# A change to a kernel

A Trainium2 kernel in raw Bass. Each change is traced through the code before it is run; then its result is given, and at the end why.

## The reference

~~~python
import numpy as np
import jax
import jax.numpy as jnp
def _softmax(x, axis=-1):
    return jax.nn.softmax(x, axis=axis)
def _gelu(x):
    return jax.nn.gelu(x, approximate=True)
def _silu(x):
    return jax.nn.silu(x)
def _sigmoid(x):
    return jax.nn.sigmoid(x)
def _layernorm(x, axis=-1, eps=1e-05):
    m = jnp.mean(x, axis=axis, keepdims=True)
    v = jnp.var(x, axis=axis, keepdims=True)
    return (x - m) / jnp.sqrt(v + eps)
def _scatter_add(tgt, idx, src, axis=0):
    return tgt.at[idx].add(src)
def _segment_sum(src, seg, n):
    return jax.ops.segment_sum(src, seg, n)
kernel_name = 'mk_cond_resid_d1_seqx_r2_b8e4bc'
def setup_inputs(seed: int=0):
    np.random.seed(seed)
    _w = jnp.asarray
    def _rec_inputs():
        import jax
        import jax.numpy as jnp
        _rk = jax.random.key(seed)
        x = 7.22e-05 + 1 * jax.random.normal(jax.random.fold_in(_rk, 1), (128, 128, 512), jnp.float32)
        _lenS = 128 - jax.random.randint(jax.random.fold_in(_rk, 7), (128,), 0, max(1, 128 // 4) + 1, jnp.int32)
        _lenS2 = 128 - jax.random.randint(jax.random.fold_in(_rk, 8), (128,), 0, max(1, 128 // 4) + 1, jnp.int32)
        cond_8 = jax.random.uniform(jax.random.fold_in(_rk, 11), (128, 8), jnp.float32, 0.0, 0.999837)
        return (x, cond_8)
    x, cond_8 = _rec_inputs()
    def _L0_cond_setup():
        import jax, jax.numpy as jnp
        import numpy as np
        key = jax.random.key(seed)
        k1, k2, k3, k4, k5 = jax.random.split(key, 5)
        B, N, T, O, G = (32, 128, 512, 512, 8)
        x = jax.random.normal(k1, (B, N, T), dtype=jnp.float32)
        y = jax.random.uniform(k2, (B, G), dtype=jnp.float32)
        weight = jax.random.normal(k3, (G, O, T), dtype=jnp.float32) * (1.0 / np.sqrt(T))
        mask = jax.random.uniform(k4, (O, T), dtype=jnp.float32)
        bias = jax.random.normal(k5, (O,), dtype=jnp.float32)
        return {'x': x, 'y': y, 'weight': weight, 'mask': mask, 'bias': bias}
    _L0_cond_all = _L0_cond_setup()
    _L0_cond_in = {k: v for k, v in _L0_cond_all.items() if k in ('weight', 'mask', 'bias')}
    del _L0_cond_all
    return {'x': x, 'cond_8': cond_8, 'L0_cond_weight': _L0_cond_in['weight'], 'L0_cond_mask': _L0_cond_in['mask'], 'L0_cond_bias': _L0_cond_in['bias']}
def reference(x, cond_8, L0_cond_weight, L0_cond_mask, L0_cond_bias):
    import jax
    import jax.numpy as jnp
    def _L0_cond_ref(x, y, weight, mask, bias):
        import jax, jax.numpy as jnp
        import numpy as np
        masked_w = weight * mask[None, :, :]
        w_bot = jnp.einsum('bg,got->bot', y, masked_w)
        return jnp.einsum('bnt,bot->bno', x, w_bot) + bias
    x = x + _L0_cond_ref(x, cond_8, L0_cond_weight, L0_cond_mask, L0_cond_bias)
    return x
_drawn_inputs = setup_inputs
def setup_inputs(seed=0):
    import zlib
    import numpy as np
    out = dict(_drawn_inputs(seed))
    spreads = {}
    factors = {}
    for name, (base, spread) in spreads.items():
        noise = np.random.default_rng([zlib.crc32(name.encode()), seed]).standard_normal(out[name].shape)
        drawn = base * np.exp(spread * noise) if base else spread * noise
        out[name] = jnp.asarray(drawn.astype(out[name].dtype))
    for name, factor in factors.items():
        out[name] = (out[name] * factor).astype(out[name].dtype)
    return out
~~~

## The kernel

This version passes the check below.

~~~python
import concourse.bass as bass
from concourse import mybir
from contextlib import ExitStack
P = 128
NB, NN, NT, NO, NG = 128, 128, 512, 512, 8
W = 32
SL = 256
SLICES = NO // SL
WINDOWS = NB // W
KT = NT // P
UNITS = WINDOWS * SLICES
GB = 2
GROUPS = W // GB
STEPS = UNITS * GROUPS
CO = 16
CS = SL // CO
BURSTS = UNITS * CS
TR = 32
TO = TR // NG
TILES = P // TR
BANK = 512
BANKS = 8
assert CS == GROUPS
XRING = 10
MASKN = 2
OUTB = 6
WARM = 7
HALF = CS // 2
EARLY = GROUPS // 2
PIECES = [(0, _g, 0, HALF) for _g in range(EARLY)] + [(0, _g, HALF, CS) for _g in range(EARLY)]
PIECES += [(0, _g, 0, CS) for _g in range(EARLY, GROUPS)]
PIECES += [(_u, _g, 0, CS) for _u in range(1, UNITS) for _g in range(GROUPS)]
LAST = len(PIECES) - 1
DONE_WITH = {(_u, _g): _m for _m, (_u, _g, _, _) in enumerate(PIECES)}
def bursts_before(m):
    if m < EARLY:
        return {2: (8, 9), 4: (10, 11), 6: (12, 13), 7: (14, 15)}.get(m, ())
    n = m - EARLY
    if n == 0:
        return (CS,)
    return () if n % 2 else tuple(b for b in (n + CS - 1, n + CS) if b < BURSTS)
AHEAD = {1, 3, 5, 7, 8, 10, 12, 14}
OWN_X = 2 * EARLY + GROUPS - EARLY
X_LEAD = 4
TAKEN = [(_b, _j) for _b in range(HALF) for _j in range(TILES)]
for _m in range(LAST + 1):
    TAKEN += [(_b, _j) for _b in bursts_before(_m) for _j in range(TILES)] + [(_m, None)]
TAKEN.append((LAST + 1, None))
BANK_OF = {_key: _i for _i, _key in enumerate(TAKEN)}
def on_vector(b, j):
    return j == 3 or j == 1 and b >= BY_VECTOR
def parts_of(b):
    if b % CS < CS - 1 and b != HALF - 1:
        return tuple((j, 0, GROUPS) for j in range(TILES))
    return tuple((j, at, at + GROUPS // 2) for at in (0, GROUPS // 2) for j in range(TILES))
BY_VECTOR = 2
DONE, _count = {}, [0, 0]
for _b in range(BURSTS):
    for _j, _, _g in parts_of(_b):
        _count[on_vector(_b, _j)] += 1
        DONE[_b, _j, _g] = _count[on_vector(_b, _j)]
LAST_UNIT = (WINDOWS - 1) * GROUPS
LOAD_W_AT = {LAST_UNIT - GROUPS + 14 + _c: _c for _c in range(0, CS, 2)}
def cond_resid_kernel(nc: bass.Bass, x, xn, w, mask, bias, yblk, eye, out):
    fp32 = mybir.dt.float32
    bf16 = mybir.dt.bfloat16
    ALU = mybir.AluOpType
    ACT = mybir.ActivationFunctionType
    ctx = ExitStack()
    with ctx:
        def sb(name, shape, dt):
            return ctx.enter_context(nc.sbuf_tensor(name, shape, dt))
        def sem(name):
            return ctx.enter_context(nc.semaphore(name))
        wbot = sb("wbot", [P, CS * GROUPS * KT * GB * CO], fp32)
        sums = wbot[:, :].rearrange("p (i q k h o) -> p i q k h o", i=CS, q=GROUPS, k=KT, h=GB)
        wm = sb("wm", [P, CS, NT], fp32)
        xs = sb("xs", [P, XRING, GB, KT, NN], fp32)
        staged = sb("staged", [P, OUTB, BANK], fp32)
        mask_sb = sb("mask_sb", [P, MASKN, NT], fp32)
        bias_sb = sb("bias_sb", [P, NO], fp32)
        y_sb = sb("y_sb", [P, WINDOWS, W * TO], fp32)
        eye_sb = sb("eye_sb", [P, P // CO + 1, P], bf16)
        ones_sb = eye_sb[:, P // CO, :]
        first_mask = xs[:, 2:2 + CS // 2, :, :, :].rearrange("p a b k n -> p (a b) (k n)")
        zeros = staged[:, 0, :].bitcast(bf16)
        ps = [ctx.enter_context(nc.psum_tensor(f"ps{i}", [P, BANK], fp32)) for i in range(BANKS)]
        s_zeros = sem("s_zeros")
        s_y = sem("s_y")
        s_y_rest = sem("s_y_rest")
        s_blank = sem("s_blank")
        s_eye = sem("s_eye")
        s_bias = sem("s_bias")
        s_w = [sem(f"s_w{i}") for i in range(CS)]
        s_mask = [sem(f"s_mask{i}") for i in range(CS)]
        s_mul_v = sem("s_mul_v")
        s_mul_p = sem("s_mul_p")
        s_x = [sem(f"s_x{i}") for i in range(XRING)]
        s_xn = [sem(f"s_xn{i}") for i in range(OUTB)]
        s_xb = sem("s_xb")
        s_s1 = sem("s_s1")
        s_ev_v = sem("s_ev_v")
        s_ev_a = sem("s_ev_a")
        s_s2 = sem("s_s2")
        s_o = sem("s_o")
        s_out = [sem(f"s_out{i}") for i in range(OUTB)]
        block = ctx.enter_context(nc.Block())
        def tile_ready(eng, b, j):
            eng.wait_ge(s_s1, b * TILES + j + 1)
            if b >= CS:
                u, c = divmod(b, CS)
                eng.wait_ge(s_s2, DONE_WITH[u - 1, c] + 1)
        def tile_place(b, j, first, end):
            u, c = divmod(b, CS)
            o = slice(j * TO, (j + 1) * TO)
            if u % 2:
                return sums[:, first:end, c, :, :, o].rearrange("p g k h o -> p (k h) g o")
            return sums[:, c, first:end, :, :, o].rearrange("p g k h o -> p (k h) g o")
        def tile_sums(b, j, first, end):
            return ps[BANK_OF[b, j] % BANKS][:, :].rearrange("p (a g o) -> p a g o", g=GROUPS, o=TO)[:, :, first:end, :]
        def tile_evicted(eng, b, j, end):
            eng.wait_ge(s_ev_v if on_vector(b, j) else s_ev_a, DONE[b, j, end])
        def masked(eng, s, c):
            if s == 0 and c < BY_VECTOR:
                eng.wait_ge(s_mul_v, c + 1)
            else:
                eng.wait_ge(s_mul_p, s * CS + c + 1 - BY_VECTOR)
        def multiply_mask(eng, s, c):
            lead = LEAD[c] if s == 0 else c - c % 2
            eng.wait_ge(s_w[lead], 16 * (s + 1))
            eng.wait_ge(s_mask[lead], 16 * (s + 1))
            by = first_mask[:, c, :] if s == 0 else mask_sb[:, c % MASKN, :]
            return eng.tensor_tensor(wm[:, c, :], wm[:, c, :], by, ALU.mult)
        def rows_of(array, m):
            u, g, c, end = PIECES[m]
            return array[u * GROUPS + g, :, c * CO * GB:end * CO * GB]
        def staged_of(m):
            u, g, c, end = PIECES[m]
            return staged[:, m % OUTB, 0:(end - c) * CO * GB]
        def stored(eng, m):
            eng.wait_ge(s_out[m % OUTB], 16 * (m // OUTB + 1))
        @block.sync
        def _(eng):
            def load_w(s, c, count):
                if s:
                    eng.wait_ge(s_s1, ((WINDOWS * s - 1) * CS + c + count) * TILES)
                eng.dma_start(wm[:, c:c + count, :], w[s, :, c:c + count, :]).then_inc(s_w[c], 16)
                if s:
                    if c >= MASKN:
                        masked(eng, s, c - 1)
                    eng.dma_start(mask_sb[:, 0:count, :], mask[s, :, c:c + count, :]).then_inc(s_mask[c], 16)
                elif c:
                    eng.dma_start(first_mask[:, c:c + count, :], mask[s, :, c:c + count, :]).then_inc(s_mask[c], 16)
            def load_x(n):
                if n >= XRING:
                    eng.wait_ge(s_s2, DONE_WITH[divmod(n - XRING, GROUPS)] + 1)
                elif n >= 2:
                    masked(eng, 0, n * 2 - 3)
                u, g = divmod(n, GROUPS)
                eng.dma_start(xs[:, n % XRING, :, :, :], x[u % WINDOWS * GROUPS + g]).then_inc(s_x[n % XRING], 16)
            def load_xn(m):
                stored(eng, m - OUTB)
                eng.dma_start(staged_of(m), rows_of(xn, m)).then_inc(s_xn[m % OUTB], 16)
            for c in range(HALF):
                load_w(0, c, 1)
            load_x(0)
            load_x(1)
            load_w(0, 8, 2)
            load_x(2)
            load_x(3)
            load_w(0, 10, 2)
            load_x(4)
            load_x(5)
            load_w(0, 12, 2)
            load_x(6)
            load_w(0, 14, 2)
            for n in range(7, XRING):
                load_x(n)
            for n in range(XRING, STEPS):
                load_x(n)
                if n in LOAD_W_AT:
                    load_w(1, LOAD_W_AT[n], 2)
                m = DONE_WITH[divmod(n - XRING, GROUPS)] + X_LEAD
                if m >= OWN_X:
                    load_xn(m)
            for m in range(DONE_WITH[divmod(STEPS - 1 - XRING, GROUPS)] + X_LEAD + 1, LAST + 1):
                load_xn(m)
        @block.scalar
        def _(eng):
            def evict(b):
                for j, first, end in parts_of(b):
                    if not on_vector(b, j):
                        tile_ready(eng, b, j)
                        eng.activation(tile_place(b, j, first, end), tile_sums(b, j, first, end),
                                       ACT.Copy).then_inc(s_ev_a, 1)
            def store_out(m):
                eng.wait_ge(s_o, m + 1)
                eng.dma_start(rows_of(out, m), staged_of(m)).then_inc(s_out[m % OUTB], 16)
            def store_last():
                for h in range(GB):
                    eng.wait_ge(s_o, LAST + h + 1)
                    eng.dma_start(out[STEPS - 1, :, h * SL:(h + 1) * SL],
                                  staged[:, LAST % OUTB, h * SL:(h + 1) * SL]).then_inc(s_out[LAST % OUTB], 16)
            eng.dma_start(y_sb[:, 0, :], yblk[0]).then_inc(s_y, 16)
            eng.dma_start(first_mask[:, 0, :], mask[0, :, 0, :]).then_inc(s_mask[0], 16)
            eng.wait_ge(s_blank, 1)
            for j in range(TILES):
                eng.dma_start(eye_sb[j * TR:j * TR + TO, :, :].rearrange("p v t -> p (v t)").bitcast(fp32),
                              eye[j]).then_inc(s_eye, 16)
            for b in range(HALF):
                evict(b)
                if b == HALF - 2:
                    eng.dma_start(bias_sb[:, :], bass.AP(tensor=bias.tensor, offset=bias.offset,
                                                         ap=[[0, P], [1, NO]])).then_inc(s_bias, 16)
            kept = 0
            for m in range(LAST + 1):
                if m == 5:
                    eng.dma_start(y_sb[:, 1:WINDOWS, :],
                                  yblk[1:WINDOWS].rearrange("w p c -> p w c")).then_inc(s_y_rest, 16)
                for i, b in enumerate(bursts_before(m)):
                    evict(b)
                    if i == 0:
                        for t in range(kept, m):
                            store_out(t)
                        kept = m
                if m - kept >= 2:
                    for t in range(kept, m):
                        store_out(t)
                    kept = m
            for t in range(kept, LAST):
                store_out(t)
            store_last()
            for i in range(OUTB):
                count = len(range(i, LAST + 1, OUTB)) + (GB - 1 if i == LAST % OUTB else 0)
                eng.wait_ge(s_out[i], 16 * count)
        @block.gpsimd
        def _(eng):
            eng.memset(eye_sb[:, :, :].rearrange("p v t -> p (v t)").bitcast(fp32), 0.0).then_inc(s_blank, 1)
            for s in range(SLICES):
                for c in range(CS):
                    if s or c >= BY_VECTOR:
                        multiply_mask(eng, s, c).then_inc(s_mul_p, 1)
        @block.vector
        def _(eng):
            def evict(b):
                for j, first, end in parts_of(b):
                    if on_vector(b, j):
                        tile_ready(eng, b, j)
                        eng.tensor_copy(tile_place(b, j, first, end), tile_sums(b, j, first, end)).then_inc(s_ev_v, 1)
            def bias_of(m):
                u, g, c, end = PIECES[m]
                o = u // WINDOWS * SL + c * CO
                width = (end - c) * CO
                return bias_sb[:, o:o + width].unsqueeze(1).to_broadcast([P, GB, width])
            def by_batch(at):
                return at.rearrange("p (b o) -> p b o", b=GB)
            def add_bias_to_x(m):
                slot = m % OUTB
                eng.wait_ge(s_xn[slot], 16 * len(range(m, OWN_X - 1, -OUTB)))
                eng.tensor_tensor(by_batch(staged_of(m)), by_batch(staged_of(m)), bias_of(m), ALU.add).then_inc(s_xb, 1)
            def add_sums(m):
                if m == 0:
                    eng.wait_ge(s_bias, 16)
                if m >= OWN_X:
                    eng.wait_ge(s_xb, m - OWN_X + 1)
                elif m >= OUTB:
                    stored(eng, m - OUTB)
                if m < LAST:
                    eng.wait_ge(s_s2, m + 1)
                    at = by_batch(staged_of(m))
                    total = ps[BANK_OF[m, None] % BANKS][:, 0:staged_of(m).shape[1]]
                    eng.tensor_tensor(at, by_batch(total), at if m >= OWN_X else bias_of(m), ALU.add).then_inc(s_o, 1)
                    return
                for h in range(GB):
                    at = staged_of(m)[:, h * SL:(h + 1) * SL]
                    eng.wait_ge(s_s2, m + h + 1)
                    eng.tensor_tensor(at, ps[BANK_OF[m + h, None] % BANKS][:, 0:SL], at, ALU.add).then_inc(s_o, 1)
            eng.memset(staged[:, 0, :], 0.0).then_inc(s_zeros, 1)
            for c in range(BY_VECTOR):
                multiply_mask(eng, 0, c).then_inc(s_mul_v, 1)
            for b in range(HALF):
                evict(b)
            for m in range(LAST + 1):
                for b in bursts_before(m):
                    evict(b)
                if OWN_X <= m + 2 <= LAST:
                    add_bias_to_x(m + 2)
                add_sums(m)
        @block.tensor
        def _(eng):
            def room(key):
                i = BANK_OF[key]
                if i >= BANKS:
                    b, j = TAKEN[i - BANKS]
                    if j is None:
                        eng.wait_ge(s_o, b + 1)
                    else:
                        tile_evicted(eng, b, j, GROUPS)
                return ps[i % BANKS]
            def burst(b):
                u, c = divmod(b, CS)
                s, win = divmod(u, WINDOWS)
                own = s * SL // P + c * CO // P
                rows = [slice(j * TR, (j + 1) * TR) for j in range(TILES)]
                bank = [ps[BANK_OF[b, j] % BANKS] for j in range(TILES)]
                ahead, behind = b in AHEAD, u == 0 and b not in AHEAD
                others = [k for k in range(KT) if k != own]
                def add_x():
                    if b == 0:
                        eng.wait_ge(s_eye, 16 * TILES)
                    for j in range(TILES):
                        if ahead:
                            room((b, j))
                        ins = eng.matmul(bank[j][:, own * P:(own + 1) * P], eye_sb[rows[j], c % (P // CO), :],
                                         ones_sb[rows[j], :], start=ahead, stop=behind)
                        if behind:
                            ins.then_inc(s_s1, 1)
                if b == 0:
                    eng.wait_ge(s_y, 16)
                if b == CS:
                    eng.wait_ge(s_y_rest, 16)
                if win == 0:
                    masked(eng, s, c)
                if ahead:
                    add_x()
                for k in [own] + others if ahead else others + [own]:
                    for j in range(TILES):
                        if not ahead and k == others[0]:
                            room((b, j))
                        ins = eng.matmul(bank[j][:, k * P:(k + 1) * P], wm[rows[j], c, k * P:(k + 1) * P],
                                         y_sb[rows[j], win, :], start=not (ahead and k == own),
                                         stop=not (behind and k == own))
                        if not behind and k == (others[-1] if ahead else own):
                            ins.then_inc(s_s1, 1)
                if behind:
                    add_x()
            def piece(m):
                u, g, c, end = PIECES[m]
                n = u * GROUPS + g
                width = (end - c) * CO
                eng.wait_ge(s_x[n % XRING], 16 * (n // XRING + 1))
                if g in (0, EARLY):
                    for j in range(TILES):
                        tile_evicted(eng, u * CS + end - 1, j, g + EARLY)
                bank = room((m, None))
                for h in range(GB):
                    if m == LAST and h:
                        bank = room((m + h, None))
                    at_h = 0 if m == LAST else h * width
                    for k in range(KT):
                        at = sums[:, g, c:end, k, h, :] if u % 2 else sums[:, c:end, g, k, h, :]
                        ins = eng.matmul(bank[:, at_h:at_h + width], xs[:, n % XRING, h, k, :], at,
                                         start=(k == 0), stop=(k == KT - 1))
                    if m == LAST or h == GB - 1:
                        ins.then_inc(s_s2, 1)
            eng.wait_ge(s_zeros, 1)
            for _ in range(WARM):
                eng.matmul(ps[BANKS - 1][:, :], zeros[:, 0:P], zeros[:, 0:BANK], start=True, stop=True)
            for b in range(HALF):
                burst(b)
            for m in range(LAST + 1):
                for b in bursts_before(m):
                    burst(b)
                piece(m)
LEAD = {_c: _c if _c < HALF else _c - _c % 2 for _c in range(CS)}
def kernel(x, cond_8, L0_cond_weight, L0_cond_mask, L0_cond_bias):
    import numpy as np
    import concourse.bacc as bacc
    from concourse.bass_utils import run_bass_kernel_spmd
    fp32 = mybir.dt.float32
    nc = bacc.Bacc("TRN2", target_bir_lowering=False, num_devices=1, dynamic_dma_scratch_size=64)
    y = np.asarray(cond_8).T
    a = {
        "x": np.asarray(x).reshape(NB // GB, GB, NN, KT, P).transpose(0, 4, 1, 3, 2),
        "xn": np.asarray(x).reshape(NB // GB, GB, NN, SLICES, SL).transpose(3, 0, 2, 1, 4).reshape(STEPS, NN, GB * SL),
        "w": np.asarray(L0_cond_weight).reshape(NG, SLICES, CS, CO, NT).transpose(1, 3, 0, 2, 4)
        .reshape(SLICES, P, CS, NT),
        "mask": np.broadcast_to(np.asarray(L0_cond_mask).reshape(SLICES, CS, CO, 1, NT).transpose(0, 2, 3, 1, 4),
                                (SLICES, CO, NG, CS, NT)).reshape(SLICES, P, CS, NT),
        "bias": np.asarray(L0_cond_bias),
    }
    blocks = np.zeros((WINDOWS, CO, NG, GB, GROUPS, TO), y.dtype)
    for o in range(CO):
        blocks[:, o, :, :, :, o % TO] = y.reshape(NG, WINDOWS, GROUPS, GB).transpose(1, 0, 3, 2)
    a["yblk"] = blocks.reshape(WINDOWS, P, W * TO)
    eye = np.zeros((TILES, TO, P // CO + 1, P), np.uint16)
    for j in range(TILES):
        for o in range(TO):
            eye[j, o, P // CO, o::TO] = 0x3F80
            for v in range(P // CO):
                eye[j, o, v, v * CO + j * TO + o] = 0x3F80
    a["eye"] = eye.reshape(TILES, TO, (P // CO + 1) * P).view(np.float32)
    arrays, aps = {}, {}
    for name, v in a.items():
        arrays[f"in_{name}"] = v = np.ascontiguousarray(v)
        aps[name] = nc.dram_tensor(f"in_{name}", v.shape, mybir.dt.from_np(v.dtype), kind="ExternalInput").ap()
    out = nc.dram_tensor("out", (STEPS, NN, GB * SL), fp32, kind="ExternalOutput").ap()
    cond_resid_kernel(nc, aps["x"], aps["xn"], aps["w"], aps["mask"], aps["bias"], aps["yblk"], aps["eye"], out)
    r = run_bass_kernel_spmd(nc, [arrays], core_ids=[0])
    got = r.results[0]["out"].reshape(SLICES, NB // GB, NN, GB, SL)
    full = np.ascontiguousarray(got.transpose(1, 3, 2, 0, 4)).reshape(NB, NN, NO)
    first = got[0, :EARLY].reshape(EARLY, NN, 2, GB, SL // 2).transpose(0, 3, 1, 2, 4)
    full[:EARLY * GB, :, :SL] = first.reshape(EARLY * GB, NN, SL)
    return full
~~~

## The check

Each version is built for the chip and then run in the instruction-level simulator with its race detector on. The run must end, and the outputs must be finite and agree with the reference within bounds. A version can fail by a data race, a semaphore race, a deadlock, NaN or inf, wrong values, a read of memory that it has not written, or a refusal by the build. The simulator fills memory that was never written with NaN and refuses most reads of bytes that still belong to an earlier tile.

## Change 1, to the kernel above

~~~diff
--- before.py
+++ after.py
@@ -39,7 +39,7 @@
     if n == 0:
         return (CS,)
     return () if n % 2 else tuple(b for b in (n + CS - 1, n + CS) if b < BURSTS)
-AHEAD = {1, 3, 5, 7, 8, 10, 12, 14}
+AHEAD = {7, 8, 10, 12, 14}
 OWN_X = 2 * EARLY + GROUPS - EARLY
 X_LEAD = 4
 TAKEN = [(_b, _j) for _b in range(HALF) for _j in range(TILES)]
@@ -47,13 +47,16 @@
     TAKEN += [(_b, _j) for _b in bursts_before(_m) for _j in range(TILES)] + [(_m, None)]
 TAKEN.append((LAST + 1, None))
 BANK_OF = {_key: _i for _i, _key in enumerate(TAKEN)}
+BARE = (0, 2, 4)
+MASKED = tuple(_c for _c in range(CS) if _c not in BARE)
 def on_vector(b, j):
-    return j == 3 or j == 1 and b >= BY_VECTOR
+    if b < BARE[-1] + 2:
+        return b in BARE
+    return j % 2 == 1
 def parts_of(b):
     if b % CS < CS - 1 and b != HALF - 1:
         return tuple((j, 0, GROUPS) for j in range(TILES))
     return tuple((j, at, at + GROUPS // 2) for at in (0, GROUPS // 2) for j in range(TILES))
-BY_VECTOR = 2
 DONE, _count = {}, [0, 0]
 for _b in range(BURSTS):
     for _j, _, _g in parts_of(_b):
@@ -61,7 +64,7 @@
         DONE[_b, _j, _g] = _count[on_vector(_b, _j)]
 LAST_UNIT = (WINDOWS - 1) * GROUPS
 LOAD_W_AT = {LAST_UNIT - GROUPS + 14 + _c: _c for _c in range(0, CS, 2)}
-def cond_resid_kernel(nc: bass.Bass, x, xn, w, mask, bias, yblk, eye, out):
+def cond_resid_kernel(nc: bass.Bass, x, xn, w, mask, mask_t, bias, yblk, eye, out):
     fp32 = mybir.dt.float32
     bf16 = mybir.dt.bfloat16
     ALU = mybir.AluOpType
@@ -83,6 +86,9 @@
         eye_sb = sb("eye_sb", [P, P // CO + 1, P], bf16)
         ones_sb = eye_sb[:, P // CO, :]
         first_mask = xs[:, 2:2 + CS // 2, :, :, :].rearrange("p a b k n -> p (a b) (k n)")
+        BT = len(BARE) * CO
+        mask_t_sb = first_mask[:, 0, 0:KT * GB * BT].rearrange("p (a o) -> p a o", o=BT)
+        one_sb = first_mask[:, 0, KT * GB * BT:KT * GB * BT + BT // 2].bitcast(bf16)
         zeros = staged[:, 0, :].bitcast(bf16)
         ps = [ctx.enter_context(nc.psum_tensor(f"ps{i}", [P, BANK], fp32)) for i in range(BANKS)]
         s_zeros = sem("s_zeros")
@@ -93,8 +99,9 @@
         s_bias = sem("s_bias")
         s_w = [sem(f"s_w{i}") for i in range(CS)]
         s_mask = [sem(f"s_mask{i}") for i in range(CS)]
-        s_mul_v = sem("s_mul_v")
-        s_mul_p = sem("s_mul_p")
+        s_mul = sem("s_mul")
+        s_mask_t = sem("s_mask_t")
+        s_one = sem("s_one")
         s_x = [sem(f"s_x{i}") for i in range(XRING)]
         s_xn = [sem(f"s_xn{i}") for i in range(OUTB)]
         s_xb = sem("s_xb")
@@ -121,10 +128,7 @@
         def tile_evicted(eng, b, j, end):
             eng.wait_ge(s_ev_v if on_vector(b, j) else s_ev_a, DONE[b, j, end])
         def masked(eng, s, c):
-            if s == 0 and c < BY_VECTOR:
-                eng.wait_ge(s_mul_v, c + 1)
-            else:
-                eng.wait_ge(s_mul_p, s * CS + c + 1 - BY_VECTOR)
+            eng.wait_ge(s_mul, len(MASKED) + c + 1 if s else MASKED.index(c) + 1)
         def multiply_mask(eng, s, c):
             lead = LEAD[c] if s == 0 else c - c % 2
             eng.wait_ge(s_w[lead], 16 * (s + 1))
@@ -149,13 +153,15 @@
                     if c >= MASKN:
                         masked(eng, s, c - 1)
                     eng.dma_start(mask_sb[:, 0:count, :], mask[s, :, c:c + count, :]).then_inc(s_mask[c], 16)
-                elif c:
+                elif c > 1 and c not in BARE:
                     eng.dma_start(first_mask[:, c:c + count, :], mask[s, :, c:c + count, :]).then_inc(s_mask[c], 16)
             def load_x(n):
                 if n >= XRING:
                     eng.wait_ge(s_s2, DONE_WITH[divmod(n - XRING, GROUPS)] + 1)
                 elif n >= 2:
                     masked(eng, 0, n * 2 - 3)
+                    if n == 2:
+                        eng.wait_ge(s_one, len(BARE))
                 u, g = divmod(n, GROUPS)
                 eng.dma_start(xs[:, n % XRING, :, :, :], x[u % WINDOWS * GROUPS + g]).then_inc(s_x[n % XRING], 16)
             def load_xn(m):
@@ -202,7 +208,8 @@
                     eng.dma_start(out[STEPS - 1, :, h * SL:(h + 1) * SL],
                                   staged[:, LAST % OUTB, h * SL:(h + 1) * SL]).then_inc(s_out[LAST % OUTB], 16)
             eng.dma_start(y_sb[:, 0, :], yblk[0]).then_inc(s_y, 16)
-            eng.dma_start(first_mask[:, 0, :], mask[0, :, 0, :]).then_inc(s_mask[0], 16)
+            eng.dma_start(first_mask[:, 0, 0:KT * GB * BT + BT // 2], mask_t).then_inc(s_mask_t, 16)
+            eng.dma_start(first_mask[:, 1, :], mask[0, :, 1, :]).then_inc(s_mask[1], 16)
             eng.wait_ge(s_blank, 1)
             for j in range(TILES):
                 eng.dma_start(eye_sb[j * TR:j * TR + TO, :, :].rearrange("p v t -> p (v t)").bitcast(fp32),
@@ -236,17 +243,35 @@
         @block.gpsimd
         def _(eng):
             eng.memset(eye_sb[:, :, :].rearrange("p v t -> p (v t)").bitcast(fp32), 0.0).then_inc(s_blank, 1)
-            for s in range(SLICES):
+            def add_one(b):
+                at = sums[:, b, :, 0, :, :]
+                o = BARE.index(b) * CO
+                eng.wait_ge(s_ev_v, DONE[b, TILES - 1, GROUPS])
+                eng.tensor_tensor(at, at, one_sb[:, o:o + CO].unsqueeze(1).unsqueeze(1).to_broadcast([P, GROUPS, GB, CO]),
+                                  ALU.add).then_inc(s_one, 1)
+            for c in MASKED:
+                multiply_mask(eng, 0, c).then_inc(s_mul, 1)
+                if c - 3 in BARE:
+                    add_one(c - 3)
+            for s in range(1, SLICES):
                 for c in range(CS):
-                    if s or c >= BY_VECTOR:
-                        multiply_mask(eng, s, c).then_inc(s_mul_p, 1)
+                    multiply_mask(eng, s, c).then_inc(s_mul, 1)
         @block.vector
         def _(eng):
             def evict(b):
                 for j, first, end in parts_of(b):
                     if on_vector(b, j):
                         tile_ready(eng, b, j)
-                        eng.tensor_copy(tile_place(b, j, first, end), tile_sums(b, j, first, end)).then_inc(s_ev_v, 1)
+                        if b in BARE:
+                            o = BARE.index(b) * CO + j * TO
+                            by = mask_t_sb[:, :, o:o + TO].unsqueeze(2).to_broadcast([P, KT * GB, GROUPS, TO])
+                            if b == BARE[0]:
+                                eng.wait_ge(s_mask_t, 16)
+                            eng.tensor_tensor(tile_place(b, j, first, end), tile_sums(b, j, first, end), by,
+                                              ALU.mult).then_inc(s_ev_v, 1)
+                        else:
+                            eng.tensor_copy(tile_place(b, j, first, end),
+                                            tile_sums(b, j, first, end)).then_inc(s_ev_v, 1)
             def bias_of(m):
                 u, g, c, end = PIECES[m]
                 o = u // WINDOWS * SL + c * CO
@@ -276,8 +301,6 @@
                     eng.wait_ge(s_s2, m + h + 1)
                     eng.tensor_tensor(at, ps[BANK_OF[m + h, None] % BANKS][:, 0:SL], at, ALU.add).then_inc(s_o, 1)
             eng.memset(staged[:, 0, :], 0.0).then_inc(s_zeros, 1)
-            for c in range(BY_VECTOR):
-                multiply_mask(eng, 0, c).then_inc(s_mul_v, 1)
             for b in range(HALF):
                 evict(b)
             for m in range(LAST + 1):
@@ -303,10 +326,10 @@
                 own = s * SL // P + c * CO // P
                 rows = [slice(j * TR, (j + 1) * TR) for j in range(TILES)]
                 bank = [ps[BANK_OF[b, j] % BANKS] for j in range(TILES)]
-                ahead, behind = b in AHEAD, u == 0 and b not in AHEAD
+                ahead, behind = b in AHEAD, u == 0 and b not in AHEAD and b not in BARE
                 others = [k for k in range(KT) if k != own]
                 def add_x():
-                    if b == 0:
+                    if b == 1:
                         eng.wait_ge(s_eye, 16 * TILES)
                     for j in range(TILES):
                         if ahead:
@@ -319,7 +342,9 @@
                     eng.wait_ge(s_y, 16)
                 if b == CS:
                     eng.wait_ge(s_y_rest, 16)
-                if win == 0:
+                if b in BARE:
+                    eng.wait_ge(s_w[c], 16)
+                elif win == 0:
                     masked(eng, s, c)
                 if ahead:
                     add_x()
@@ -342,6 +367,8 @@
                 if g in (0, EARLY):
                     for j in range(TILES):
                         tile_evicted(eng, u * CS + end - 1, j, g + EARLY)
+                if m == 0:
+                    eng.wait_ge(s_one, len(BARE))
                 bank = room((m, None))
                 for h in range(GB):
                     if m == LAST and h:
@@ -379,6 +406,13 @@
                                 (SLICES, CO, NG, CS, NT)).reshape(SLICES, P, CS, NT),
         "bias": np.asarray(L0_cond_bias),
     }
+    bare = [c * CO + o for c in BARE for o in range(CO)]
+    mask_t = np.broadcast_to(np.asarray(L0_cond_mask)[bare].reshape(len(bare), KT, 1, P).transpose(3, 1, 2, 0),
+                             (P, KT, GB, len(bare))).reshape(P, KT * GB * len(bare))
+    one = np.zeros((P, len(bare)), np.uint16)
+    for i, o in enumerate(bare):
+        one[o, i] = 0x3F80
+    a["mask_t"] = np.concatenate([mask_t, one.view(np.float32)], axis=1)
     blocks = np.zeros((WINDOWS, CO, NG, GB, GROUPS, TO), y.dtype)
     for o in range(CO):
         blocks[:, o, :, :, :, o % TO] = y.reshape(NG, WINDOWS, GROUPS, GB).transpose(1, 0, 3, 2)
@@ -395,7 +429,7 @@
         arrays[f"in_{name}"] = v = np.ascontiguousarray(v)
         aps[name] = nc.dram_tensor(f"in_{name}", v.shape, mybir.dt.from_np(v.dtype), kind="ExternalInput").ap()
     out = nc.dram_tensor("out", (STEPS, NN, GB * SL), fp32, kind="ExternalOutput").ap()
-    cond_resid_kernel(nc, aps["x"], aps["xn"], aps["w"], aps["mask"], aps["bias"], aps["yblk"], aps["eye"], out)
+    cond_resid_kernel(nc, aps["x"], aps["xn"], aps["w"], aps["mask"], aps["mask_t"], aps["bias"], aps["yblk"], aps["eye"], out)
     r = run_bass_kernel_spmd(nc, [arrays], core_ids=[0])
     got = r.results[0]["out"].reshape(SLICES, NB // GB, NN, GB, SL)
     full = np.ascontiguousarray(got.transpose(1, 3, 2, 0, 4)).reshape(NB, NN, NO)
~~~

### Trace

1. The hunks in diff order.
- `AHEAD` loses 1, 3 and 5, so those bursts add the identity last.
- `BARE=(0,2,4)` and `MASKED` appear, and `on_vector` is rewritten. This touches `DONE`, `s_ev_v` and `s_ev_a`.
- The kernel signature gains `mask_t`.
- `mask_t_sb` and `one_sb` become views of `first_mask[:,0,:]`, which is in `xs` slot 2.
- `s_mul` replaces `s_mul_v`/`s_mul_p`, and `s_mask_t` and `s_one` are new.
- `masked` is rewritten.
- `load_w` at s=0 skips the masks of 0, 1, 2 and 4, and `load_x(2)` also waits for `s_one`.
- The scalar queue loads `mask_t` and mask 1 in place of mask 0.
- Pool multiplies all of `MASKED` and runs `add_one`.
- Vector evicts bare bursts with a multiply, and its own mask multiplies go.
- PE: bare bursts add no identity and wait for `s_w[c]` in place of `masked`, the `s_eye` wait moves to burst 1, and piece 0 waits for `s_one`.
- The host builds `mask_t` and passes it.

2. Sizes of the new views. `BT=48` and `KT*GB*BT=8*48=384`, plus `BT//2=24`, gives 408 fp32 columns of the 512 in `first_mask[:,0,:]`. The host's `np.concatenate` gives 384+24=408, which matches the DMA destination. `one_sb` is 24 fp32 seen as 48 bf16. The bounds hold.

3. Is the bare product right? A tile's PSUM view is `(a g o)` = 8 by 16 by 4. `tile_place` is `(k h) g o`, also 8, 16, 4, and `by` is `mask_t_sb[:, :, o:o+4]` unsqueezed and broadcast to 8, 16, 4. The host places `mask[o, k*128+p]` at partition p, column (k,h,o). Since y mixes only the g rows and the mask does not depend on g, multiplying after the sum is equal. One input is in PSUM and one in SBUF. The Trainium skill (PSUM) allows a VectorE instruction at most one PSUM tensor input, so the operands are legal.

4. Is the identity right? Bursts 0, 2 and 4 have `own = c*16//128 = 0`, and `add_one` touches `sums[:, b, :, 0, :, :]`, shape [P,16,2,16]. `one[o,i]=0x3F80` puts one at partition o for output o of `bare`. The slice `o:o+16` with `o = index*16` picks the right burst. Pool reads only SBUF here.

5. Is `add_one` ordered? It waits for `DONE[b, 3, GROUPS]` on `s_ev_v`. Vector counts are 4 after burst 0, 8 after burst 2 and 12 after burst 4; scalar counts reach 12 after bursts 1, 3 and 5. All four tiles of a bare burst are vector's, so the wait covers them. PE reads `sums` first in piece 0, after `s_one` reaches 3. Closed.

6. Can `load_x(2)` overwrite live bytes in slot 2? It waits for `masked(0,1)`, which is `MASKED.index(1)+1 = 1`, covering mask 1, and `s_one>=3`. The third `add_one` follows burst 4's vector evictions, so every read of `mask_t_sb` and `one_sb` is done. For n=3..9 the index 2n-3 is 3, 5, ..., 15, all in `MASKED`; even neighbours 6 to 14 come before their odd ones on Pool, and masks 2 and 4 are never loaded. Closed by those two waits.

7. Does that wait stall the start? Pool's order is 1, 3 (add 0), 5 (add 2), 6, 7 (add 4). Weights 0 to 7 are issued before `load_x(2)`, and masks 3, 5, 6 and 7 with them, while mask 1 comes from the scalar queue. PE bursts 0 to 4 need y, weights, eye and evictions only. No x is needed before piece 0. The first phase moves.

8. PE groups. For a bare burst `ahead` and `behind` are both false, so each k has `start=True, stop=True`, and the increment falls at `k == own`, which is last. There are four increments per burst as before. Bursts 1, 3, 5 and 6 are behind: own is written with start, then `add_x` adds and increments. The own column's flag is still set, because the own product is the bank's last starting write before `add_x`. Burst 1 carries the `s_eye` wait, and burst 0 no longer reads `eye_sb`. Piece 0's `tile_evicted` on burst 7 with cumulative counts also covers bursts 1 to 6.

9. Which increments went with the removed mask loads? Before, each even s_mask in 0, 2, 4 got 16 at s=0: mask 0 from `eng.dma_start(first_mask[:, 0, :], mask[0, :, 0, :]).then_inc(s_mask[0], 16)`, and masks 2 and 4 from `load_w`. Now the first is replaced by `.then_inc(s_mask_t, 16)` and `.then_inc(s_mask[1], 16)`, and `elif c > 1 and c not in BARE:` skips the other two.

10. Who waits for them at s=1? `multiply_mask` keeps its body. The hunk headers leave old lines 131 to 148 and new lines 135 to 152 untouched, 18 each. The body reads `lead = LEAD[c] if s == 0 else c - c % 2`, then `eng.wait_ge(s_mask[lead], 16 * (s + 1))`. For s=1, c=0 the lead is 0 and the wait is for 32.

11. Can `s_mask[0]` reach 32? The only remaining increment is `load_w(1, 0, 2)`, reached at n = `LAST_UNIT - GROUPS + 14` = 48-16+14 = 46. It adds 16 once. `LOAD_W_AT` holds c=0 once, since its keys are distinct. The total is 16, so Pool stops at its first s=1 multiply. `s_w[0]` does reach 32, because `load_w(0,0,1)` still loads the weights. Leads 2 and 4 would fall short the same way, at 16 of 32; lead 6 gets both.

12. What follows. `s_mul` stays at `len(MASKED)` = 13. Burst 64 (u=4, s=1, win=0) calls `masked(eng, 1, 0)`, a wait for 14, and PE stops. On sync, `load_w(1,2,2)` at n=48 issues its weights, then `masked(eng, 1, 1)` waits for 15 and stops. Vector and scalar then wait for `s_s1` of burst 64. No engine can supply the missing 16.

13. Anything failing earlier? `wm` reloads at s=1 wait for the last first-slice burst that reads their rows, through `s_s1`. Bare bursts read `wm` after `s_w[c]` at 16, and Pool never writes those rows at s=0. After burst 5, scalar and vector take separate tiles, which are separate banks. No earlier race or wrong read shows up.

14. Weighing. The new arithmetic and the reuse of slot 2 hold. The certain fault, on every schedule, is the wait for 32 on `s_mask[0]`, which has lost one of its two increments. Forecast: the run hangs at the start of the second slice.

Verdict before the run: it deadlocks (chance of passing: 3 in 100).

### Result

The version deadlocked.

~~~text
DeadlockException: Deadlock detected!
simulate(): machine quiescent with 42 timeline(s) still parked — deadlock:
  core 0 I-1027: parked on SemWait { wait: SyncWait { sync_type: semaphore, id: 162, ant_name: Some("s_o"), wait_mode: sem_ge_imm, wait_value: Some(49), wait_reg: None }, receive_overhead_ns: 4 }
  core 0 I-1710: parked on SemWait { wait: SyncWait { sync_type: semaphore, id: 122, ant_name: Some("s_mask0"), wait_mode: sem_ge_imm, wait_value: Some(32), wait_reg: None }, receive_overhead_ns: 35 }
  core 0 I-227: parked on SemWait { wait: SyncWait { sync_type: semaphore, id: 138, ant_name: Some("s_mul"), wait_mode: sem_ge_imm, wait_value: Some(15), wait_reg: None }, receive_overhead_ns: 0 }
  core 0 I-2285: parked on SemWait { wait: SyncWait { sync_type: semaphore, id: 153, ant_name: Some("s_xn2"), wait_mode: sem_ge_imm, wait_value: Some(80), wait_reg: None }, receive_overhead_ns: 7 }
  core 0 I-4945: parked on SemWait { wait: SyncWait { sync_type: semaphore, id: 162, ant_name: Some("s_o"), wait_mode: sem_ge_imm, wait_value: Some(49), wait_reg: None }, receive_overhead_ns: 29 }
[cut]
~~~

## Trying a fix

Steps 9 to 11 found it: `s_mask0` parked at 32 is their wait, and `s_mul` at 15 is sync's from step 12. `s_xn2` at 80 is xn piece 50, queued behind sync, hence `s_o` at 49. The count must drop one load for leads in `BARE`.

~~~diff
--- before.py
+++ after.py
@@ -133,5 +133,5 @@
             lead = LEAD[c] if s == 0 else c - c % 2
             eng.wait_ge(s_w[lead], 16 * (s + 1))
-            eng.wait_ge(s_mask[lead], 16 * (s + 1))
+            eng.wait_ge(s_mask[lead], 16 * (s + (lead not in BARE)))
             by = first_mask[:, c, :] if s == 0 else mask_sb[:, c % MASKN, :]
             return eng.tensor_tensor(wm[:, c, :], wm[:, c, :], by, ALU.mult)
~~~

In slice 1, leads 0, 2 and 4 now wait for 16, the full count of their only mask load; the others still wait for 32. In slice 0 every lead of `MASKED` lies outside `BARE`, so it keeps 16. Pool can then release sync's waits for 15 and above. No space or order changes. The remaining risk is a fault in the second slice or in final values that the deadlock hid; the bare product and identity recount correctly. Chance of passing: 91 in 100.

The patched version gave wrong values.

~~~text
output 0 (128, 128, 512): relative error 1.503e-01 (under 2e-2 is asked for); farthest at (34, 90, 64): 6.467557907104492 for 0.9242892265319824
~~~

### A second try, on top of the first

The first fault is gone: the run ends, and a wrong value it hid shows. Batch 34 is in window 1, group 1; output 64 is the first of c = 4. `wm` stays resident for all four windows of a slice, but Pool multiplies only `MASKED` in slice 0, and Vector applies `mask_t_sb` only to bursts 0, 2 and 4. Bursts 16, 18, 20 and their window 2 and 3 fellows use unmasked weights: 48 of 512 outputs in 96 of 128 batches, about 7%, which suits an error of 0.15. The `for c in MASKED:` loop set it off. The three rows need masking after their window 0 reads and before bursts 16, 18 and 20. `mask_sb` is idle in slice 0; `mask_t_sb` is overwritten by x. Those loads restore the missing 16s, so the wait returns to `16 * (s + 1)`.

~~~diff
--- before.py
+++ after.py
@@ -129,10 +129,13 @@
             eng.wait_ge(s_ev_v if on_vector(b, j) else s_ev_a, DONE[b, j, end])
         def masked(eng, s, c):
-            eng.wait_ge(s_mul, len(MASKED) + c + 1 if s else MASKED.index(c) + 1)
+            eng.wait_ge(s_mul, CS + c + 1 if s else (MASKED + BARE).index(c) + 1)
         def multiply_mask(eng, s, c):
             lead = LEAD[c] if s == 0 else c - c % 2
             eng.wait_ge(s_w[lead], 16 * (s + 1))
-            eng.wait_ge(s_mask[lead], 16 * (s + (lead not in BARE)))
-            by = first_mask[:, c, :] if s == 0 else mask_sb[:, c % MASKN, :]
+            eng.wait_ge(s_mask[lead], 16 * (s + 1))
+            if s == 0 and c not in BARE:
+                by = first_mask[:, c, :]
+            else:
+                by = mask_sb[:, (c if s else c // 2) % MASKN, :]
             return eng.tensor_tensor(wm[:, c, :], wm[:, c, :], by, ALU.mult)
         def rows_of(array, m):
@@ -183,4 +186,8 @@
             for n in range(7, XRING):
                 load_x(n)
+            for c in BARE:
+                if c == BARE[-1]:
+                    masked(eng, 0, BARE[0])
+                eng.dma_start(mask_sb[:, c // 2 % MASKN, :], mask[0, :, c, :]).then_inc(s_mask[c], 16)
             for n in range(XRING, STEPS):
                 load_x(n)
@@ -254,4 +261,7 @@
                 if c - 3 in BARE:
                     add_one(c - 3)
+            for c in BARE:
+                eng.wait_ge(s_s1, (c + 1) * TILES)
+                multiply_mask(eng, 0, c).then_inc(s_mul, 1)
             for s in range(1, SLICES):
                 for c in range(CS):
@@ -345,5 +355,5 @@
                 if b in BARE:
                     eng.wait_ge(s_w[c], 16)
-                elif win == 0:
+                elif win == 0 or (u == 1 and c in BARE):
                     masked(eng, s, c)
                 if ahead:
~~~

Pool masks rows 0, 2 and 4 as multiplies 14 to 16, after `s_s1` shows their first reads done; bursts 16, 18 and 20 wait for them. Mask 4 reuses slot 0 after count 14. Slice 1 overwrites `mask_sb` only after `s_s1` passes burst 49, beyond PE's wait for 16. The loads precede `load_x(10)`, whose wait needs burst 16, so no cycle forms. No space is added. The main risk is a miscounted wait or an unseen third fault. Chance of passing: 91 in 100.

The patched version passed the check.

The run confirms that both faults are gone under the check; the patched version was not run on a chip. The patch cures them by masking the three rows before their later uses, with waits that their data and slots need. It gives up part of the change: the three dropped mask loads and multiplies return, later, and sync holds `load_x(10)` behind mask 4's wait. No hunk ran alone. The first try's "the bare product and identity recount correctly" is false for the product: it held for unit 0 alone.

## Why change 1 failed

The rule comes from the code: a wait above the total of all increments is never met. Before the change, each slice loaded every lead's mask once, so `16 * (s + 1)` matched the loads. A chip would be expected to hang too; the Trainium skill's hang guide names unsatisfiable semaphore waits as a cause. The chip was not run.

The second fault has its own rule, also from the code: a product moved from shared data to one of its readers has to be applied for every other reader as well. Before the change, each row of `wm` was multiplied in place before window 0 read it, so all four windows of the slice used masked weights. No semaphore could show the loss, because the later bursts read valid bytes in a valid order.

The trace in hindsight. The forecast was right. Steps 9 to 11 decided it, by counting one increment of 16 against a wait for 32.

Step 7 is false at "PE bursts 0 to 4 need y, weights, eye and evictions only": bursts 1 and 3 also call `masked(eng, s, c)` and so wait for masks 1 and 3 and Pool's multiplies.

Step 12 is false at "Burst 64 (u=4, s=1, win=0) calls `masked(eng, 1, 0)`, a wait for 14, and PE stops": PE runs out of banks at burst 58, tile 2, which takes the bank of piece 48. Also false there is "Vector and scalar then wait for `s_s1` of burst 64": vector stops in `add_bias_to_x(50)`, before `add_sums(48)`, and scalar likely in `store_out(48)`.

Step 13 noted "Pool never writes those rows at s=0" but did not follow those rows into units 1 to 3. Its "No earlier race or wrong read shows up" is false: bursts 16, 18 and 20 read unmasked weights before the hang. Step 14's "The new arithmetic and the reuse of slot 2 hold" is therefore false for the arithmetic of those units, as the first try's wrong values showed. The patched version multiplies the rows after window 0 has read them and has PE wait at u=1.

To carry over. When a change drops a load for some indices, recount every later cumulative wait on that load's semaphore, and check each later reader of the data that the dropped step used to prepare, here the windows after the first.
